# A change to a kernel

A Trainium2 kernel in raw Bass. Each change is traced through the code before it is run; then its result is given, and at the end why.

## The inputs

From the reference program:

~~~python
kernel_name = 'mk_prb_d1_jaxref_r8_bd8a87'
~~~

The reference program's inputs, by name, type and shape:

~~~text
L0_attn_x: float32 [8, 512, 128]
L0_attn_W1q: float32 [128, 128]
L0_attn_b1q: float32 [128]
L0_attn_W2q: float32 [128, 128]
L0_attn_b2q: float32 [128]
L0_attn_W1k: float32 [128, 128]
L0_attn_b1k: float32 [128]
L0_attn_W2k: float32 [128, 128]
L0_attn_b2k: float32 [128]
L0_attn_W1v: float32 [128, 128]
L0_attn_b1v: float32 [128]
L0_attn_W2v: float32 [128, 128]
L0_attn_b2v: float32 [128]
L0_attn_ln_w: float32 [128]
L0_attn_ln_b: float32 [128]
L0_ffn_Ws1: float32 [128, 512]
L0_ffn_bs1: float32 [512]
L0_ffn_Ws2: float32 [256, 128]
L0_ffn_bs2: float32 [128]
L0_ffn_We1: float32 [12, 128, 768]
L0_ffn_be1: float32 [12, 768]
L0_ffn_We2: float32 [12, 384, 128]
L0_ffn_be2: float32 [12, 128]
L0_ffn_Wr: float32 [128, 12]
L0_ffn_br: float32 [12]
~~~

## The kernel

This version passes the check below. Parts that the changes do not touch are left out, as marked.

~~~python
import concourse.bass as bass
from concourse import mybir
from contextlib import ExitStack
P = 128
BATCH, SEQ, D = 8, 512, 128
TOKENS = BATCH * SEQ
TPB = SEQ // P
TILES = TOKENS // P
E, TOP = 12, 2
HS, HR = 2 * D, 3 * D
CS, CR = HS // P, HR // P
SLOTS = 256
SUB = SLOTS // P
EXPERT_TILES = (TOP * TOKENS + E * (SLOTS - 1)) // SLOTS
ALL_SLOTS = EXPERT_TILES * SLOTS
SUBTILES = ALL_SLOTS // P
EPS = 1e-5
INV_SCALE = 1.0 / float(128 * 256) ** 0.5
INV_TAU = 1.0 / 1.5
MASKED = -3.0e38
ASSIGN = TOP * TILES
ET = E * TILES
PAIRS = BATCH // 2
E_PAIRS = EXPERT_TILES // 2
CHUNK = 16
INV_STEPS = ASSIGN // CHUNK
RING = 2
C_ID = 0
C_MASK = C_ID + P
C_BEFORE = C_MASK + SEQ
C_REV = C_BEFORE + P
C_TILE = C_REV + ET
C_IOTA = C_TILE + EXPERT_TILES * E
C_TOKEN = C_IOTA + P
C_ALL = C_TOKEN + ASSIGN
# ... lines 36 to 38 left out
B_ALL = B_S1 + 2 * CS
R_BR = 0
R_B2V = R_BR + E
R_LNW = R_B2V + D
R_LNB = R_LNW + D
R_BS2 = R_LNB + D
R_ALL = R_BS2 + D
W1_ALL = 2 * HR + 2 * CR
W2_ALL = CR * D + D
def block_kernel(nc, x, w1, w2, ws1, ws2, expert1, expert2, wr, consts, bias_cols, bias_rows, out):
    fp32, fp32r, fp16 = mybir.dt.float32, mybir.dt.float32r, mybir.dt.float16
    i32, u32 = mybir.dt.int32, mybir.dt.uint32
    ALU, ACT, AX = mybir.AluOpType, mybir.ActivationFunctionType, mybir.AxisListType
    ds = bass.ds
    x_tiled = x.rearrange("b (t p) d -> p (b t) d", p=P)
    out_tiled = out.rearrange("b (t p) d -> p (b t) d", p=P)
    xn_rows = nc.dram_tensor("xn_rows", [TOKENS, D], fp32, kind="Internal").ap()
    slot_y = nc.dram_tensor("slot_y", [ALL_SLOTS, D], fp32, kind="Internal").ap()
    xn_tiled = xn_rows.rearrange("(t p) d -> p t d", p=P)
    slot_y_tiled = slot_y.rearrange("(t p) d -> p t d", p=P)
    expert1_rows = expert1.rearrange("e p h -> (e p) h")
    expert2_rows = expert2.rearrange("e p h -> (e p) h")
    ctx = ExitStack()
    with ctx:
        def sb(name, shape, dt=fp32):
            return ctx.enter_context(nc.sbuf_tensor(name, shape, dt))
        def sem(name):
            return ctx.enter_context(nc.semaphore(name))
        def sems(*names):
            return [sem(n) for n in names]
# ... lines 69 to 83 left out
        bcol = sb("bcol", [P, B_ALL])
        brow = sb("brow", [P, R_ALL])
        ident = cst[:, C_ID:C_ID + P]
        mask = cst[:, C_MASK:C_MASK + SEQ]
        rev = cst[:, C_REV:C_REV + ET]
        tile_no = cst[:, C_TILE:C_TILE + EXPERT_TILES * E]
        token = cst[:, C_TOKEN:C_TOKEN + ASSIGN]
        before16, ones16, zeros16, iota16 = (sb(n, [P, P], fp16) for n in ("before16", "ones16", "zeros16", "iota16"))
        qbias = sb("qbias", [P, 1])
        lnb_bs2 = sb("lnb_bs2", [P, D])
        half_neg = sb("half_neg", [P, TILES])
        x_stats = sb("x_stats", [P, TILES, 6])
        x_mean, x_rstd, x_shift = (sb(n, [P, TILES]) for n in ("x_mean", "x_rstd", "x_shift"))
        var_eps, diff = sb("var_eps", [P, TILES]), sb("diff", [P, TILES])
        xn_st = sb("xn_st", [P, 2, TPB, D])
        xnT_st = sb("xnT_st", [P, 2, SEQ])
        scratch = sb("scratch", [P, 9 * ET])
        lg, lg2, hit, total, cum, pos, ones_et = (scratch[:, n * ET:(n + 1) * ET] for n in range(7))
        picked = hit
        best = sb("best", [P, TOP, TILES])
        first = sb("first", [P, TILES])
# ... lines 105 to 112 left out
        owner = sb("owner", [P, EXPERT_TILES], i32)
# ... lines 114 to 120 left out
        eact = sT[:, 0, 0:CR, :].rearrange("p c (u s) -> p u c s", u=2)
# ... lines 122 to 128 left out
        e1_sb = scratch[:, 0:2 * W1_ALL].rearrange("p (u n) -> p u n", u=2)
        e1_hi, e1_lo = sb("e1_hi", [P, 2, 2 * HR], fp32r), sb("e1_lo", [P, 2, 2 * HR], fp32r)
        eb1 = sb("eb1", [P, 2, 2 * CR])
        e2_sb = xnT_st
        eb2 = e2_sb[:, :, CR * D:W2_ALL]
        idx_st = sb("idx_st", [P, 2, SUB], u32)
        xs_sb = xn_st[:, :, 0:SUB, :]
        xsT_hi, xsT_lo = sb("xsT_hi", [P, 2, SLOTS], fp32r), sb("xsT_lo", [P, 2, SLOTS], fp32r)
        egate = gate_sb[:, :, 0:SLOTS]
        ys_sb = h_sb[:, 0, :].rearrange("p (u s d) -> p u s d", u=2, d=D)
# ... lines 139 to 142 left out
        bank = [ctx.enter_context(nc.psum_tensor(f"bank{i}", [P, 512], fp32)) for i in range(8)]
# ... lines 144 to 147 left out
        a_xn, a_xn_act, a_tr, a_st, a_hi, a_lo, a_lg = sems("a_xn", "a_xn_act", "a_tr", "a_st", "a_hi", "a_lo", "a_lg")
# ... lines 149 to 153 left out
        e_x, e_w1, e_w2, e_st = (sems(f"{n}0", f"{n}1") for n in ("e_x", "e_w1", "e_w2", "e_st"))
        e_idx, e_tr, e_xhi, e_xlo, e_whi, e_wlo = sems("e_idx", "e_tr", "e_xhi", "e_xlo", "e_whi", "e_wlo")
        e_g, e_a, e_gate, e_act, e_y, e_yev = sems("e_g", "e_a", "e_gate", "e_act", "e_y", "e_yev")
        e_side, wait_holder = sems("e_side", "wait_holder")
        c_k, c_s, c_mask, c_o, c_stat, c_step, c_var, c_rstd, c_shift, c_on = sems(
            "c_k", "c_s", "c_mask", "c_o", "c_stat", "c_step", "c_var", "c_rstd", "c_shift", "c_on")
        d_g, d_a, d_gate, d_act, d_y, d_acc = sems("d_g", "d_a", "d_gate", "d_act", "d_y", "d_acc")
        gathered = sems("gathered0", "gathered1")
        f_idx, f_weight, f_w, f_res, f_scaled, f_y0, f_done, stored = sems(
            "f_idx", "f_weight", "f_w", "f_res", "f_scaled", "f_y0", "f_done", "stored")
        B_ITEMS, D_ITEMS = 3 * BATCH, CS * BATCH
        SIDE_PAIRS = TILES // 2
        QT = TILES // 4
        HALF = TILES // 2
        block = ctx.enter_context(nc.Block())
        @block.sync
        def _(sp):
# ... lines 171 to 176 left out
            sp.dma_start(brow[:, :], bias_rows).then_inc(bias_in, 16)
            sp.dma_start(bcol[:, :], bias_cols).then_inc(bias_in, 16)
            for n in range(3):
                sp.dma_start(w1_sb[:, n * D:(n + 1) * D], w1[n]).then_inc(w_in, 16)
                sp.dma_start(w2_sb[:, n, :], w2[n]).then_inc(w_in, 16)
            sp.dma_start(ws1_sb[:, :], ws1).then_inc(w_in, 16)
            sp.dma_start(ws2_sb[:, :, :], ws2.rearrange("(c p) d -> p c d", p=P)).then_inc(w_in, 16)
            with sp.Fori(0, PAIRS) as i:
                for u in range(2):
                    b = 2 * i + u
                    sp.wait_ge(a_xn, b + 1 + RING)
                    sp.sem_inc(wait_holder, 1)
                    sp.wait_ge(a_xn_act, b + 1)
                    sp.wait_ge(a_keep[u], 16 * i + 16)
                    sp.dma_start(xn_tiled[:, ds(b * TPB, TPB), :], xn_st[:, u, :, :]).then_inc(a_keep[u], 16)
            def load(j, u):
                e = sp.value_load(owner[0:1, ds(j, 1)], min_val=0, max_val=E - 1)
                sp.wait_ge(e_wlo, j + 1)
                sp.sem_inc(wait_holder, 1)
                sp.dma_start(e1_sb[:, u, :], expert1_rows[ds(e * P, P), :]).then_inc(e_w1[u], 16)
                sp.wait_ge(e_yev, j + 1)
                sp.sem_inc(wait_holder, 1)
                sp.dma_start(e2_sb[:, u, :], expert2_rows[ds(e * P, P), :]).then_inc(e_w2[u], 16)
            def store(j, u):
                sp.wait_ge(e_yev, j + 1 + RING)
                sp.dma_start(slot_y_tiled[:, ds(j * SUB, SUB), :], ys_sb[:, u, :, :]).then_inc(e_st[u], 16)
            sp.wait_ge(r_owner, 1)
            sp.wait_ge(a_lo, BATCH + RING)
            load(0, 0)
            load(1, 1)
            with sp.Fori(0, E_PAIRS - 1) as i:
                for u in range(2):
                    load(2 * i + u + 2, u)
                    store(2 * i + u, u)
            load(EXPERT_TILES - 1, 0)
            for j in range(EXPERT_TILES - 3, EXPERT_TILES):
                store(j, j % 2)
            with sp.Fori(0, BATCH) as b:
                sp.wait_ge(f_done, b + 1 + RING)
                sp.dma_start(out_tiled[:, ds(b * TPB, TPB), :], acc[:, ds(b * TPB, TPB), :]).then_inc(stored, 16)
            sp.wait_ge(stored, 16 * BATCH)
        @block.gpsimd
        def _(pool):
            pool.sem_inc(a_lo, RING)
            nc.gpsimd.memset(half_neg[:, :], -0.5).then_inc(set_up, 1)
            nc.gpsimd.memset(ones16[:, :], 1.0).then_inc(set_up, 1)
# ... lines 223 to 225 left out
            for h in range(2):
                at = slice(h * HALF, (h + 1) * HALF)
                pool.wait_ge(a_var, h + 1)
                nc.gpsimd.tensor_tensor(x_rstd[:, at], var_eps[:, at], half_neg[:, at], ALU.pow).then_inc(a_rstd, 1)
            with pool.Fori(0, PAIRS) as i:
                for u in range(2):
                    b = 2 * i + u
                    pool.wait_ge(a_hi, b + 1 + RING)
                    nc.gpsimd.tensor_tensor(xT_lo[:, ds(b * SEQ, SEQ)], xnT_st[:, u, :],
                                            xT_hi[:, ds(b * SEQ, SEQ)].bitcast(fp32), ALU.subtract).then_inc(a_lo, 1)
            pool.wait_ge(w_high, 2)
            nc.gpsimd.tensor_tensor(w1_lo[:, :], w1_sb[:, :], w1_hi[:, :].bitcast(fp32), ALU.subtract).then_inc(w_low, 1)
            nc.gpsimd.tensor_tensor(ws1_lo[:, :], ws1_sb[:, :], ws1_hi[:, :].bitcast(fp32), ALU.subtract).then_inc(w_low, 1)
            def gather_rows(j, u):
                pool.wait_ge(e_tr, j + 1)
                nc.gpsimd.tensor_copy(idx_st[:, u, :], slot_token[:, ds(j * SUB, SUB)]).then_inc(e_idx, 1)
                pool.wait_ge(e_idx, j + 1)
                pool.sem_inc(wait_holder, 1)
                for s in range(SUB):
                    nc.gpsimd.indirect_dma_start(xs_sb[:, u, s, :], None, xn_rows,
                                                 bass.IndirectOffsetOnAxis(ap=idx_st[:, u, s:s + 1], axis=0)).then_inc(e_x[u], 16)
            def prepare(i):
                at = ds(2 * i, 2)
                nc.gpsimd.tensor_tensor(acc[:, at, :], x_all[:, at, :], lnb_bs2[:, :].unsqueeze(1).to_broadcast([P, 2, D]),
                                        ALU.add).then_inc(e_side, 1)
                nc.gpsimd.tensor_tensor(v_all[:, at, :], v_all[:, at, :],
                                        brow[:, R_B2V:R_B2V + D].unsqueeze(1).to_broadcast([P, 2, D]), ALU.add).then_inc(e_side, 1)
# ... lines 253 to 264 left out
            def gather_back(b, u):
                pool.wait_ge(f_done, b + 1)
                nc.gpsimd.tensor_copy(yidx_st[:, u, :, :], slot[:, :, ds(b * TPB, TPB)]).then_inc(f_idx, 1)
                pool.wait_ge(f_idx, b + 1)
                pool.sem_inc(wait_holder, 1)
                for k in range(TOP):
                    for t in range(TPB):
                        nc.gpsimd.indirect_dma_start(y_st[:, u, k, t, :], None, slot_y,
                                                     bass.IndirectOffsetOnAxis(ap=yidx_st[:, u, k, t:t + 1], axis=0)
                                                     ).then_inc(gathered[u], 16)
# ... lines 275 to 282 left out
        def _(act):
            for s in (a_st, a_hi, b_gelu, b_evac, e_xhi, e_gate, c_on, d_gate):
                act.sem_inc(s, RING)
            for h in range(2):
                act.wait_ge(a_shift, h + 1)
                with act.Fori(h * PAIRS // 2, (h + 1) * PAIRS // 2) as i:
# ... lines 289 to 295 left out
                    for u in range(2):
# ... lines 297 to 300 left out
                        nc.scalar.activation(xnT_st[:, u, :], bank[4 + u][:, :], ACT.Copy).then_inc(a_st, 1)
                        nc.scalar.activation(xT_hi[:, ds(b * SEQ, SEQ)], bank[4 + u][:, :], ACT.Copy).then_inc(a_hi, 1)
            act.wait_ge(w_in, 16 * 8)
            nc.scalar.activation(w1_hi[:, :], w1_sb[:, :], ACT.Copy).then_inc(w_high, 1)
            nc.scalar.activation(ws1_hi[:, :], ws1_sb[:, :], ACT.Copy).then_inc(w_high, 1)
            act.wait_ge(bias_in, 48)
            nc.scalar.mul(qbias[:, :], bcol[:, B_2:B_2 + 1], INV_SCALE).then_inc(w_high, 1)
            act.wait_ge(w_high, 3)
            def gelu(m, n, h):
                act.wait_ge(b_h, m + 1)
                act.wait_ge(b_o, m + 1)
                nc.scalar.activation(h_sb[:, h, :], bank[h][:, :], ACT.Gelu, bias=bcol[:, B_1 + n:B_1 + n + 1]).then_inc(b_gelu, 1)
            def evac(m, b, n, h):
                act.wait_ge(b_o, m + 1 + RING)
                if n == 0:
                    nc.scalar.activation(qT_all[:, ds(b * SEQ, SEQ)], bank[2 + h][:, :], ACT.Identity,
                                         bias=qbias[:, :], scale=INV_SCALE).then_inc(b_evac, 1)
                elif n == 1:
                    nc.scalar.activation(kT_all[:, ds(b * SEQ, SEQ)], bank[2 + h][:, :], ACT.Identity,
                                         bias=bcol[:, B_2 + 1:B_2 + 2]).then_inc(b_evac, 1)
                else:
                    nc.scalar.activation(v_all[:, ds(b * TPB, TPB), :],
                                         bank[2 + h][:, :].rearrange("p (t d) -> p t d", d=D), ACT.Copy).then_inc(b_evac, 1)
            def qkv_pair(i):
                for k in range(6):
                    gelu(6 * i + k, k % 3, k % 2)
                    if k:
                        evac(6 * i + k - 1, 2 * i + (k - 1) // 3, (k - 1) % 3, (k - 1) % 2)
                evac(6 * i + 5, 2 * i + 1, 2, 1)
            qkv_pair(0)
            with act.Fori(1, PAIRS) as i:
                qkv_pair(i)
            act.wait_ge(r_gap, 1)
            nc.scalar.activation(ratio[:, :], gap[:, :], ACT.Exp, scale=INV_TAU).then_inc(r_exp, 1)
            THIRD = 2 * HR // CR
            def weight_high(j, u, pair, c):
                if c == 0:
                    act.wait_ge(e_w1[u], 16 * pair + 16)
                    act.wait_ge(e_y, j + 1)
                at = slice(c * THIRD, (c + 1) * THIRD)
                nc.scalar.activation(e1_hi[:, u, at], e1_sb[:, u, at], ACT.Copy).then_inc(e_whi, 1)
            def rows_high(j, u):
                act.wait_ge(e_tr, j + 1 + RING)
                nc.scalar.activation(xsT_hi[:, u, :], bank[2 + u][:, 0:SLOTS], ACT.Copy).then_inc(e_xhi, 1)
            def expert_gates(j, u, next_pair):
                for c in range(CR):
                    m = CR * j + c
                    g = (CR * u + c) % 2
                    act.wait_ge(e_g, m + 1)
                    act.wait_ge(e_act, m + 1)
                    nc.scalar.activation(egate[:, g, :], bank[4 + g][:, 0:SLOTS], ACT.Gelu,
                                         bias=eb1[:, u, CR + c:CR + c + 1]).then_inc(e_gate, 1)
                    if next_pair is not None:
                        weight_high(j + 1, 1 - u, next_pair, c)
                if next_pair is not None:
                    rows_high(j + 1, 1 - u)
            for c in range(CR):
                weight_high(0, 0, 0, c)
            rows_high(0, 0)
            with act.Fori(0, E_PAIRS) as i:
                for u in range(2):
                    expert_gates(2 * i + u, u, i + u)
            expert_gates(EXPERT_TILES - 1, 0, None)
            def y_scale(b, u):
                act.wait_ge(gathered[u], 16 * TOP * TPB * (b // 2 + 1) if isinstance(b, int) else 16 * TOP * TPB * (turn[0] + 1))
                for k in range(TOP):
                    for t in range(TPB):
                        last = nc.scalar.activation(y_st[:, u, k, t, :], y_st[:, u, k, t, :], ACT.Copy,
                                                    scale=weight[:, k, ds(b * TPB + t, 1)])
                last.then_inc(f_scaled, 1)
            turn = [None]
            act.wait_ge(f_weight, 1)
            act.wait_ge(e_st[0], 16 * (EXPERT_TILES - E_PAIRS) + 16)
            act.wait_ge(e_st[1], 16 * E_PAIRS + 16)
            act.wait_ge(e_side, 2 * SIDE_PAIRS)
            with act.Fori(0, PAIRS) as i:
                turn[0] = i
                for u in range(2):
                    b = 2 * i + u
                    act.wait_ge(c_o, b + 1)
                    nc.scalar.activation(kT_st[:, u, :], kT_all[:, ds(b * SEQ, SEQ)], ACT.Copy).then_inc(c_k, 1)
                for k in range(2 * CS):
                    m = 2 * CS * i + k
                    c = k % CS
                    act.wait_ge(d_g, m + 1)
                    act.wait_ge(d_act, m + 1)
                    nc.scalar.activation(gate_sb[:, k % 2, :], bank[4 + k % 2][:, :], ACT.Gelu,
                                         bias=bcol[:, B_S1 + CS + c:B_S1 + CS + c + 1]).then_inc(d_gate, 1)
                    if k == 0:
                        act.wait_ge(c_shift, i + 1)
                        for u in range(2):
                            for t in range(TPB):
                                s = u * TPB + t
                                last = nc.scalar.activation(on_all[:, ds((2 * i + u) * TPB + t, 1), :].rearrange("p a d -> p (a d)"),
                                                            bank[u][:, t * D:(t + 1) * D], ACT.Identity,
                                                            bias=o_shift[:, s:s + 1], scale=o_rstd[:, s:s + 1])
                            last.then_inc(c_on, 1)
                y_scale(2 * i, 0)
                y_scale(2 * i + 1, 1)
        @block.vector
        def _(dve):
            steps = [0]
            def step(ins):
                steps[0] += 1
                ins.then_inc(r_step, 1)
                dve.wait_ge(r_step, steps[0])
            def moments(stats, mean, var, dif, counter, base, made):
                even, odd = stats[:, :, 1], stats[:, :, 4]
                nc.vector.tensor_tensor(mean, even, odd, ALU.add).then_inc(counter, 1)
                nc.vector.tensor_tensor(dif, even, odd, ALU.subtract).then_inc(counter, 1)
                nc.vector.tensor_tensor(var, stats[:, :, 2], stats[:, :, 5], ALU.add).then_inc(counter, 1)
                dve.wait_ge(counter, base + 3)
                nc.vector.tensor_tensor(dif, dif, dif, ALU.mult).then_inc(counter, 1)
                nc.vector.tensor_scalar(var, var, 1.0 / D, EPS, ALU.mult, ALU.add).then_inc(counter, 1)
                nc.vector.tensor_scalar(mean, mean, 0.5, None, ALU.mult).then_inc(counter, 1)
                dve.wait_ge(counter, base + 6)
                nc.vector.scalar_tensor_tensor(var, dif, 0.25, var, ALU.mult, ALU.add).then_inc(made, 1)
            for s in (a_xn, e_act, e_wlo, e_xlo, e_yev, c_mask, d_act, d_acc, f_done):
                dve.sem_inc(s, RING)
            for h in range(2):
                for q in (2 * h, 2 * h + 1):
                    dve.wait_ge(x_in[q], 16)
                    with dve.Fori(q * QT // 2, (q + 1) * QT // 2) as t:
                        for s in range(2):
                            last = nc.vector.bn_stats(x_stats[:, ds(2 * t + s, 1), :].rearrange("p a d -> p (a d)"),
                                                      x_all[:, ds(2 * t + s, 1), :].rearrange("p a d -> p (a d)"))
                        last.then_inc(a_stat, 1)
                dve.wait_ge(a_stat, (h + 1) * HALF // 2)
                at = slice(h * HALF, (h + 1) * HALF)
                moments(x_stats[:, at, :], x_mean[:, at], var_eps[:, at], diff[:, at], a_step, 6 * h, a_var)
            for h in range(2):
                at = slice(h * HALF, (h + 1) * HALF)
                dve.wait_ge(a_rstd, h + 1)
                nc.vector.scalar_tensor_tensor(x_shift[:, at], x_mean[:, at], -1.0, x_rstd[:, at], ALU.mult, ALU.mult).then_inc(a_shift, 1)
                with dve.Fori(h * PAIRS // 2, (h + 1) * PAIRS // 2) as i:
                    for u in range(2):
# ... lines 437 to 439 left out
                        for t in range(TPB - 1):
                            last = nc.vector.tensor_scalar(xn_st[:, u, t, :],
                                                           x_all[:, ds(b * TPB + t, 1), :].rearrange("p a d -> p (a d)"),
                                                           x_mean[:, ds(b * TPB + t, 1)], x_rstd[:, ds(b * TPB + t, 1)],
                                                           ALU.subtract, ALU.mult)
                        last.then_inc(a_xn, 1)
            dve.wait_ge(const_in, 16)
            dve.wait_ge(bias_in, 48)
            nc.vector.tensor_copy(before16[:, :], cst[:, C_BEFORE:C_BEFORE + P]).then_inc(cast, 1)
            nc.vector.tensor_copy(iota16[:, :], cst[:, C_IOTA:C_IOTA + P]).then_inc(cast, 1)
            nc.vector.tensor_tensor(lnb_bs2[:, :], brow[:, R_LNB:R_LNB + D], brow[:, R_BS2:R_BS2 + D], ALU.add).then_inc(cast, 1)
            def et(ap):
                return ap.rearrange("p (e t) -> p e t", t=TILES)
            def te(ap):
                return ap.rearrange("p (e t) -> p t e", t=TILES)
            def over_e(ap):
                return ap.unsqueeze(1).to_broadcast([P, E, TILES])
            def over_t(ap):
                return ap.unsqueeze(2).to_broadcast([P, E, TILES])
# ... lines 459 to 501 left out
            with dve.Fori(0, INV_STEPS // 2) as i:
                for u in range(2):
# ... lines 504 to 511 left out
                    for c in range(CHUNK):
                        last = nc.vector.tensor_scalar(high_token[:, u, c, :], iota16[:, 0:SUBTILES], high_st[:, u, c:c + 1],
                                                       token_st[:, u, c:c + 1], ALU.is_equal, ALU.mult)
                    last.then_inc(i_high, 1)
            step(nc.vector.tensor_tensor(ended[:, :].rearrange("p (j e) -> p j e", e=E),
                                         tile_end[:, :].unsqueeze(1).to_broadcast([P, EXPERT_TILES, E]),
                                         tile_no.rearrange("p (j e) -> p j e", e=E), ALU.is_le))
            step(nc.vector.tensor_reduce(owner_f[:, :], ended[:, :].rearrange("p (j e) -> p j e", e=E), AX.X, ALU.add))
            nc.vector.tensor_scalar(owner[:, :], owner_f[:, :], float(E - 1), None, ALU.min).then_inc(r_owner, 1)
            dve.wait_ge(i_done, 1)
            nc.vector.tensor_scalar(slot_token[:, :], bank[4][:, 0:SUBTILES], float(TOKENS // 2), None, ALU.add).then_inc(i_map, 1)
            dve.wait_ge(r_exp, 1)
            step(nc.vector.tensor_scalar(denom[:, :], ratio[:, :], 1.0, None, ALU.add))
            step(nc.vector.reciprocal(weight[:, 0, :], denom[:, :]))
            nc.vector.tensor_tensor(weight[:, 1, :], ratio[:, :], weight[:, 0, :], ALU.mult).then_inc(f_weight, 1)
            THIRD = 2 * HR // CR
            def weight_low(j, u, c):
                if c == 0:
                    nc.vector.tensor_copy(eb1[:, u, :], e1_sb[:, u, 2 * HR:W1_ALL])
                dve.wait_ge(e_whi, CR * j + c + 1)
                at = slice(c * THIRD, (c + 1) * THIRD)
                ins = nc.vector.tensor_tensor(e1_lo[:, u, at], e1_sb[:, u, at], e1_hi[:, u, at].bitcast(fp32), ALU.subtract)
                if c == CR - 1:
                    ins.then_inc(e_wlo, 1)
            def rows_low(j, u):
                dve.wait_ge(e_xhi, j + 1 + RING)
                nc.vector.tensor_tensor(xsT_lo[:, u, :], bank[2 + u][:, 0:SLOTS], xsT_hi[:, u, :].bitcast(fp32),
                                        ALU.subtract).then_inc(e_xlo, 1)
            def expert_rows(j, u, pair, more):
                for c in range(CR):
                    m = CR * j + c
                    g = (CR * u + c) % 2
                    dve.wait_ge(e_a, m + 1)
                    dve.wait_ge(e_gate, m + 1 + RING)
                    nc.vector.scalar_tensor_tensor(eact[:, u, c, :], bank[6 + g][:, 0:SLOTS], eb1[:, u, c:c + 1],
                                                   egate[:, g, :], ALU.add, ALU.mult).then_inc(e_act, 1)
                    if more:
                        if c == 0:
                            dve.wait_ge(e_w1[1 - u], 16 * (pair + u) + 16)
                        weight_low(j + 1, 1 - u, c)
                if more:
                    rows_low(j + 1, 1 - u)
                dve.wait_ge(e_y, j + 1 + RING)
                dve.wait_ge(e_st[u], 16 * pair + 16)
                for s in range(SUB):
                    last = nc.vector.tensor_tensor(ys_sb[:, u, s, :], bank[s][:, 0:D], eb2[:, u, :], ALU.add)
                last.then_inc(e_yev, 1)
            dve.wait_ge(e_w1[0], 16)
            for c in range(CR):
                weight_low(0, 0, c)
            rows_low(0, 0)
            with dve.Fori(0, E_PAIRS) as i:
                for u in range(2):
                    expert_rows(2 * i + u, u, i, True)
            expert_rows(EXPERT_TILES - 1, 0, E_PAIRS, False)
            def scores_out(i, k):
                u, j = k // TPB, k % TPB
                w = SEQ - j * P
                dve.wait_ge(c_s, 2 * TPB * i + k + 1)
                nc.vector.tensor_tensor(sT[:, u, j, 0:w], bank[2 + k % 2][:, 0:w], mask[:, 0:w], ALU.mult).then_inc(c_mask, 1)
            def row_stats(b, u):
                dve.wait_ge(c_o, b + 1 + RING)
                for t in range(TPB):
                    last = nc.vector.bn_stats(o_stats[:, u * TPB + t, :], bank[u][:, t * D:(t + 1) * D])
                last.then_inc(c_stat, 1)
            def shared_act(i, k):
                m = 2 * CS * i + k
                c = k % CS
                dve.wait_ge(d_a, m + 1)
                dve.wait_ge(d_gate, m + 1 + RING)
                if c == 0:
                    dve.wait_ge(d_y, 2 * i + k // CS + 1)
                nc.vector.scalar_tensor_tensor(act_sb[:, k // CS, c, :], bank[6 + k % 2][:, :], bcol[:, B_S1 + c:B_S1 + c + 1],
                                               gate_sb[:, k % 2, :], ALU.add, ALU.mult).then_inc(d_act, 1)
            def add_attention(b):
                at = ds(b * TPB, TPB)
                dve.wait_ge(c_on, b + 1 + RING)
                nc.vector.tensor_tensor(on_all[:, at, :], on_all[:, at, :],
                                        brow[:, R_LNW:R_LNW + D].unsqueeze(1).to_broadcast([P, TPB, D]), ALU.mult).then_inc(f_w, 1)
                dve.wait_ge(f_w, b + 1)
                nc.vector.tensor_tensor(acc[:, at, :], acc[:, at, :], on_all[:, at, :], ALU.add).then_inc(f_res, 1)
            def add_shared(b, u):
                at = ds(b * TPB, TPB)
                dve.wait_ge(d_y, b + 1 + RING)
                dve.wait_ge(f_res, b + 1)
                nc.vector.tensor_tensor(acc[:, at, :], acc[:, at, :], bank[2 + u][:, :].rearrange("p (t d) -> p t d", d=D),
                                        ALU.add).then_inc(d_acc, 1)
            def add_experts(b, u):
                at = ds(b * TPB, TPB)
                dve.wait_ge(f_scaled, b + 1)
                dve.wait_ge(d_acc, b + 1 + RING)
                nc.vector.tensor_tensor(acc[:, at, :], acc[:, at, :], y_st[:, u, 0, :, :], ALU.add).then_inc(f_y0, 1)
                dve.wait_ge(f_y0, b + 1)
                nc.vector.tensor_tensor(acc[:, at, :], acc[:, at, :], y_st[:, u, 1, :, :], ALU.add).then_inc(f_done, 1)
# ... lines 606 to 629 left out
        def _(pe):
# ... lines 631 to 633 left out
            def split_mm(dst, w_high, w_low, x_high, x_low):
                mm(dst, w_high, x_high, start=True, stop=False)
                mm(dst, w_high, x_low, start=False, stop=False)
                return mm(dst, w_low, x_high, start=False, stop=True)
# ... lines 638 to 655 left out
            def hidden(m, b, n, h):
                pe.wait_ge(b_gelu, m + 1)
                split_mm(bank[h][:, :], w1_hi[:, n * D:(n + 1) * D], w1_lo[:, n * D:(n + 1) * D],
                         xT_hi[:, ds(b * SEQ, SEQ)], xT_lo[:, ds(b * SEQ, SEQ)]).then_inc(b_h, 1)
            def second(m, n, h):
                pe.wait_ge(b_gelu, m + 1 + RING)
                pe.wait_ge(b_evac, m + 1)
                if n < 2:
                    mm(bank[2 + h][:, :], w2_sb[:, n, :], h_sb[:, h, :], start=True, stop=True).then_inc(b_o, 1)
                else:
                    for t in range(TPB):
                        last = mm(bank[2 + h][:, t * D:(t + 1) * D], h_sb[:, h, t * P:(t + 1) * P], w2_sb[:, n, :],
                                  start=True, stop=True)
                    last.then_inc(b_o, 1)
            def qkv_pair(i):
                for k in range(6):
                    hidden(6 * i + k, 2 * i + k // 3, k % 3, k % 2)
                    if k:
                        second(6 * i + k - 1, (k - 1) % 3, (k - 1) % 2)
                second(6 * i + 5, 2, 1)
# ... lines 676 to 680 left out
            pe.wait_ge(set_up, 4)
            mm(bank[6][:, 0:ET], before16[:, :], taken[:, :], start=True, stop=True).then_inc(r_rank, 1)
            mm(bank[7][:, 0:ET], ones16[:, :], taken[:, :], start=True, stop=True).then_inc(r_rank, 1)
            with pe.Fori(1, PAIRS) as i:
                qkv_pair(i)
            mm(bank[4][:, 0:SUBTILES], zeros16[:, :], zeros16[:, 0:SUBTILES], start=True, stop=False)
            with pe.Fori(0, INV_STEPS // 2) as i:
                for u in range(2):
                    pe.wait_ge(i_high, 2 * i + u + 1)
                    for c in range(CHUNK):
                        last = mm(bank[4][:, 0:SUBTILES], low_hot[:, u, c, :], high_token[:, u, c, :], start=False, stop=False)
                    last.then_inc(i_mm, 1)
            mm(bank[4][:, 0:SUBTILES], zeros16[:, :], zeros16[:, 0:SUBTILES], start=False, stop=True).then_inc(i_done, 1)
            def slot_transposes(j, u, pair):
                pe.wait_ge(e_x[u], 16 * SUB * pair + 16 * SUB)
                pe.wait_ge(e_xlo, j + 1)
                for s in range(SUB):
                    last = nc.tensor.transpose(bank[2 + u][:, s * P:(s + 1) * P], xs_sb[:, u, s, :], ident)
                last.then_inc(e_tr, 1)
            def expert(j, u, pair, more):
                pe.wait_ge(e_wlo, j + 1 + RING)
                pe.wait_ge(e_xlo, j + 1 + RING)
                for c in range(CR):
                    m = CR * j + c
                    g = (CR * u + c) % 2
                    pe.wait_ge(e_gate, m + 1)
                    at = slice(HR + c * P, HR + (c + 1) * P)
                    split_mm(bank[4 + g][:, 0:SLOTS], e1_hi[:, u, at], e1_lo[:, u, at], xsT_hi[:, u, :], xsT_lo[:, u, :]).then_inc(e_g, 1)
                    pe.wait_ge(e_act, m + 1)
                    at = slice(c * P, (c + 1) * P)
                    split_mm(bank[6 + g][:, 0:SLOTS], e1_hi[:, u, at], e1_lo[:, u, at], xsT_hi[:, u, :], xsT_lo[:, u, :]).then_inc(e_a, 1)
                if more:
                    slot_transposes(j + 1, 1 - u, pair + u)
                pe.wait_ge(e_w2[u], 16 * pair + 16)
                pe.wait_ge(e_yev, j + 2)
                for c in range(CR):
                    pe.wait_ge(e_act, CR * j + c + 1 + RING)
                    for s in range(SUB):
                        last = mm(bank[s][:, 0:D], eact[:, u, c, s * P:(s + 1) * P], e2_sb[:, u, c * D:(c + 1) * D],
                                  start=(c == 0), stop=(c == CR - 1))
                last.then_inc(e_y, 1)
            pe.wait_ge(b_evac, B_ITEMS + RING)
            pe.wait_ge(i_map, 1)
            slot_transposes(0, 0, 0)
            with pe.Fori(0, E_PAIRS) as i:
                for u in range(2):
                    expert(2 * i + u, u, i, True)
            expert(EXPERT_TILES - 1, 0, E_PAIRS, False)
            def scores(i, k):
                u, j = k // TPB, k % TPB
                b = 2 * i + u
                if j == 0:
                    pe.wait_ge(c_k, b + 1)
                pe.wait_ge(c_mask, 2 * TPB * i + k + 1)
                mm(bank[2 + k % 2][:, 0:SEQ - j * P], kT_st[:, u, j * P:(j + 1) * P],
                   qT_all[:, ds(b * SEQ + j * P, SEQ - j * P)], start=True, stop=True).then_inc(c_s, 1)
            def attend(i, u):
                b = 2 * i + u
                pe.wait_ge(c_mask, 2 * TPB * i + TPB * (u + 1) + RING)
                pe.wait_ge(c_on, b + 1)
                for t in range(TPB):
                    for j in range(t + 1):
                        last = mm(bank[u][:, t * D:(t + 1) * D], sT[:, u, j, (t - j) * P:(t - j + 1) * P],
                                  v_all[:, ds(b * TPB + j, 1), :].rearrange("p a d -> p (a d)"), start=(j == 0), stop=(j == t))
                last.then_inc(c_o, 1)
            def shared_up(i, k):
                m = 2 * CS * i + k
                c = k % CS
                at = ds((2 * i + k // CS) * SEQ, SEQ)
                pe.wait_ge(d_gate, m + 1)
                cols = slice(HS + c * P, HS + (c + 1) * P)
                split_mm(bank[4 + k % 2][:, :], ws1_hi[:, cols], ws1_lo[:, cols], xT_hi[:, at], xT_lo[:, at]).then_inc(d_g, 1)
                pe.wait_ge(d_act, m + 1)
                cols = slice(c * P, (c + 1) * P)
                split_mm(bank[6 + k % 2][:, :], ws1_hi[:, cols], ws1_lo[:, cols], xT_hi[:, at], xT_lo[:, at]).then_inc(d_a, 1)
            def shared_down(i, u):
                pe.wait_ge(d_act, 2 * CS * i + CS * (u + 1) + RING)
                pe.wait_ge(c_mask, 2 * TPB * (i + 1) + RING)
                for t in range(TPB):
                    for c in range(CS):
                        last = mm(bank[2 + u][:, t * D:(t + 1) * D], act_sb[:, u, c, t * P:(t + 1) * P], ws2_sb[:, c, :],
                                  start=(c == 0), stop=(c == CS - 1))
                last.then_inc(d_y, 1)
            pe.wait_ge(e_yev, EXPERT_TILES + RING)
            pe.wait_ge(e_side, 2 * SIDE_PAIRS)
            with pe.Fori(0, PAIRS) as i:
                pe.wait_ge(d_acc, 2 * i + RING)
                for k in range(TPB + 2):
                    scores(i, k)
# ... lines 770 to 779 left out
def kernel(**inputs):
# ... lines 781 to 783 left out
    def a(name):
        return np.ascontiguousarray(inputs["L0_" + name])
# ... lines 786 to 789 left out
    c[:, C_MASK:C_MASK + P] = col >= row
    c[:, C_BEFORE:C_BEFORE + P] = row < col
    c[:, C_REV:C_REV + ET] = np.repeat(E - np.arange(E), TILES)
    c[:, C_TILE:C_IOTA] = np.repeat(np.arange(EXPERT_TILES), E)
    c[:, C_IOTA:C_TOKEN] = col
    c[:, C_TOKEN:C_ALL] = np.tile(np.arange(TILES), TOP)[None, :] * P + row - TOKENS // 2
    cols = [a(f"attn_b1{n}") for n in "qkv"] + [a("attn_b2q"), a("attn_b2k")]
    cols = np.concatenate([np.stack(cols), a("ffn_bs1").reshape(-1, P)])
    rows = np.concatenate([a("ffn_br"), a("attn_b2v"), a("attn_ln_w"), a("attn_ln_b"), a("ffn_bs2")])
    be1 = a("ffn_be1").reshape(E, 2 * CR, P).transpose(0, 2, 1)
    we2 = a("ffn_We2").reshape(E, CR, P, D).transpose(0, 2, 1, 3).reshape(E, P, CR * D)
    be2 = np.broadcast_to(a("ffn_be2")[:, None, :], (E, P, D))
    arrays = {
        "x": a("attn_x"), "w1": np.stack([a(f"attn_W1{n}") for n in "qkv"]), "w2": np.stack([a(f"attn_W2{n}") for n in "qkv"]),
        "ws1": a("ffn_Ws1"), "ws2": a("ffn_Ws2"), "expert1": np.concatenate([a("ffn_We1"), be1], axis=2),
        "expert2": np.concatenate([we2, be2], axis=2), "wr": a("ffn_Wr"), "consts": c,
        "bias_cols": np.ascontiguousarray(cols.T), "bias_rows": np.ascontiguousarray(np.broadcast_to(rows[None, :], (P, rows.size))),
    }
    nc = bacc.Bacc("TRN2", target_bir_lowering=False, num_devices=1)
    args = [nc.dram_tensor(f"in_{n}", v.shape, mybir.dt.from_np(v.dtype), kind="ExternalInput").ap() for n, v in arrays.items()]
    out = nc.dram_tensor("out_0", (BATCH, SEQ, D), mybir.dt.float32, kind="ExternalOutput").ap()
    block_kernel(nc, *args, out)
    r = run_bass_kernel_spmd(nc, [{f"in_{n}": v for n, v in arrays.items()}], core_ids=[0])
    return r.results[0]["out_0"]
~~~

## The check

Each version is built for the chip and then run in the instruction-level simulator with its race detector on. The run must end, and the outputs must be finite and agree with the reference within bounds. A version can fail by a data race, a semaphore race, a deadlock, NaN or inf, wrong values, a read of memory that it has not written, or a refusal by the build. The simulator fills memory that was never written with NaN and refuses most reads of bytes that still belong to an earlier tile.

## Change 1, to the kernel above

~~~diff
--- before.py
+++ after.py
@@ -92,6 +92,7 @@
         qbias = sb("qbias", [P, 1])
         lnb_bs2 = sb("lnb_bs2", [P, D])
         half_neg = sb("half_neg", [P, TILES])
+        table_in = sb("table_in", [P, 1])
         x_stats = sb("x_stats", [P, TILES, 6])
         x_mean, x_rstd, x_shift = (sb(n, [P, TILES]) for n in ("x_mean", "x_rstd", "x_shift"))
         var_eps, diff = sb("var_eps", [P, TILES]), sb("diff", [P, TILES])
@@ -189,27 +190,40 @@
                     sp.wait_ge(a_xn_act, b + 1)
                     sp.wait_ge(a_keep[u], 16 * i + 16)
                     sp.dma_start(xn_tiled[:, ds(b * TPB, TPB), :], xn_st[:, u, :, :]).then_inc(a_keep[u], 16)
-            def load(j, u):
-                e = sp.value_load(owner[0:1, ds(j, 1)], min_val=0, max_val=E - 1)
-                sp.wait_ge(e_wlo, j + 1)
+            def owner_rows(j):
+                return ds(sp.value_load(owner[0:1, ds(j, 1)], min_val=0, max_val=E - 1) * P, P)
+            def load_first(j, u):
+                rows = owner_rows(j)
+                sp.wait_ge(e_wlo, CR * (j + 1))
                 sp.sem_inc(wait_holder, 1)
-                sp.dma_start(e1_sb[:, u, :], expert1_rows[ds(e * P, P), :]).then_inc(e_w1[u], 16)
+                sp.dma_start(e1_sb[:, u, :], expert1_rows[rows, :]).then_inc(e_w1[u], 16)
+            def load_second(j, u):
+                rows = owner_rows(j)
                 sp.wait_ge(e_yev, j + 1)
                 sp.sem_inc(wait_holder, 1)
-                sp.dma_start(e2_sb[:, u, :], expert2_rows[ds(e * P, P), :]).then_inc(e_w2[u], 16)
+                sp.dma_start(e2_sb[:, u, :], expert2_rows[rows, :]).then_inc(e_w2[u], 16)
             def store(j, u):
                 sp.wait_ge(e_yev, j + 1 + RING)
                 sp.dma_start(slot_y_tiled[:, ds(j * SUB, SUB), :], ys_sb[:, u, :, :]).then_inc(e_st[u], 16)
             sp.wait_ge(r_owner, 1)
+            load_first(0, 0)
+            load_first(1, 1)
             sp.wait_ge(a_lo, BATCH + RING)
-            load(0, 0)
-            load(1, 1)
-            with sp.Fori(0, E_PAIRS - 1) as i:
-                for u in range(2):
-                    load(2 * i + u + 2, u)
-                    store(2 * i + u, u)
-            load(EXPERT_TILES - 1, 0)
+            load_second(0, 0)
+            load_second(1, 1)
+            load_first(2, 0)
+            with sp.Fori(0, (EXPERT_TILES - 4) // 2) as i:
+                for u in range(2):
+                    j = 2 * i + 2 + u
+                    load_second(j, u)
+                    store(j - 2, u)
+                    load_first(j + 1, 1 - u)
             for j in range(EXPERT_TILES - 3, EXPERT_TILES):
+                load_second(j, j % 2)
+                store(j - 2, j % 2)
+                if j + 1 < EXPERT_TILES:
+                    load_first(j + 1, (j + 1) % 2)
+            for j in range(EXPERT_TILES - 2, EXPERT_TILES):
                 store(j, j % 2)
             with sp.Fori(0, BATCH) as b:
                 sp.wait_ge(f_done, b + 1 + RING)
@@ -332,12 +346,11 @@
                 qkv_pair(i)
             act.wait_ge(r_gap, 1)
             nc.scalar.activation(ratio[:, :], gap[:, :], ACT.Exp, scale=INV_TAU).then_inc(r_exp, 1)
-            THIRD = 2 * HR // CR
+            nc.scalar.activation(table_in[:, :], bcol[:, 0:1], ACT.Gelu)
             def weight_high(j, u, pair, c):
                 if c == 0:
                     act.wait_ge(e_w1[u], 16 * pair + 16)
-                    act.wait_ge(e_y, j + 1)
-                at = slice(c * THIRD, (c + 1) * THIRD)
+                at = slice(c * 2 * P, (c + 1) * 2 * P)
                 nc.scalar.activation(e1_hi[:, u, at], e1_sb[:, u, at], ACT.Copy).then_inc(e_whi, 1)
             def rows_high(j, u):
                 act.wait_ge(e_tr, j + 1 + RING)
@@ -351,15 +364,17 @@
                     nc.scalar.activation(egate[:, g, :], bank[4 + g][:, 0:SLOTS], ACT.Gelu,
                                          bias=eb1[:, u, CR + c:CR + c + 1]).then_inc(e_gate, 1)
                     if next_pair is not None:
+                        if c == 1:
+                            rows_high(j + 1, 1 - u)
                         weight_high(j + 1, 1 - u, next_pair, c)
-                if next_pair is not None:
-                    rows_high(j + 1, 1 - u)
             for c in range(CR):
                 weight_high(0, 0, 0, c)
             rows_high(0, 0)
-            with act.Fori(0, E_PAIRS) as i:
-                for u in range(2):
-                    expert_gates(2 * i + u, u, i + u)
+            expert_gates(0, 0, 0)
+            with act.Fori(0, E_PAIRS - 1) as i:
+                expert_gates(2 * i + 1, 1, i + 1)
+                expert_gates(2 * i + 2, 0, i + 1)
+            expert_gates(EXPERT_TILES - 2, 1, E_PAIRS)
             expert_gates(EXPERT_TILES - 1, 0, None)
             def y_scale(b, u):
                 act.wait_ge(gathered[u], 16 * TOP * TPB * (b // 2 + 1) if isinstance(b, int) else 16 * TOP * TPB * (turn[0] + 1))
@@ -415,8 +430,9 @@
                 nc.vector.tensor_scalar(mean, mean, 0.5, None, ALU.mult).then_inc(counter, 1)
                 dve.wait_ge(counter, base + 6)
                 nc.vector.scalar_tensor_tensor(var, dif, 0.25, var, ALU.mult, ALU.add).then_inc(made, 1)
-            for s in (a_xn, e_act, e_wlo, e_xlo, e_yev, c_mask, d_act, d_acc, f_done):
+            for s in (a_xn, e_act, e_xlo, e_yev, c_mask, d_act, d_acc, f_done):
                 dve.sem_inc(s, RING)
+            dve.sem_inc(e_wlo, RING * CR)
             for h in range(2):
                 for q in (2 * h, 2 * h + 1):
                     dve.wait_ge(x_in[q], 16)
@@ -524,20 +540,19 @@
             step(nc.vector.tensor_scalar(denom[:, :], ratio[:, :], 1.0, None, ALU.add))
             step(nc.vector.reciprocal(weight[:, 0, :], denom[:, :]))
             nc.vector.tensor_tensor(weight[:, 1, :], ratio[:, :], weight[:, 0, :], ALU.mult).then_inc(f_weight, 1)
-            THIRD = 2 * HR // CR
-            def weight_low(j, u, c):
+            def weight_low(j, u, pair, c):
                 if c == 0:
+                    dve.wait_ge(e_w1[u], 16 * pair + 16)
                     nc.vector.tensor_copy(eb1[:, u, :], e1_sb[:, u, 2 * HR:W1_ALL])
                 dve.wait_ge(e_whi, CR * j + c + 1)
-                at = slice(c * THIRD, (c + 1) * THIRD)
-                ins = nc.vector.tensor_tensor(e1_lo[:, u, at], e1_sb[:, u, at], e1_hi[:, u, at].bitcast(fp32), ALU.subtract)
-                if c == CR - 1:
-                    ins.then_inc(e_wlo, 1)
+                at = slice(c * 2 * P, (c + 1) * 2 * P)
+                nc.vector.tensor_tensor(e1_lo[:, u, at], e1_sb[:, u, at], e1_hi[:, u, at].bitcast(fp32),
+                                        ALU.subtract).then_inc(e_wlo, 1)
             def rows_low(j, u):
                 dve.wait_ge(e_xhi, j + 1 + RING)
                 nc.vector.tensor_tensor(xsT_lo[:, u, :], bank[2 + u][:, 0:SLOTS], xsT_hi[:, u, :].bitcast(fp32),
                                         ALU.subtract).then_inc(e_xlo, 1)
-            def expert_rows(j, u, pair, more):
+            def expert_act(j, u, next_pair):
                 for c in range(CR):
                     m = CR * j + c
                     g = (CR * u + c) % 2
@@ -545,25 +560,32 @@
                     dve.wait_ge(e_gate, m + 1 + RING)
                     nc.vector.scalar_tensor_tensor(eact[:, u, c, :], bank[6 + g][:, 0:SLOTS], eb1[:, u, c:c + 1],
                                                    egate[:, g, :], ALU.add, ALU.mult).then_inc(e_act, 1)
-                    if more:
+                    if next_pair is not None:
+                        if c == 1:
+                            rows_low(j + 1, 1 - u)
                         if c == 0:
-                            dve.wait_ge(e_w1[1 - u], 16 * (pair + u) + 16)
-                        weight_low(j + 1, 1 - u, c)
-                if more:
-                    rows_low(j + 1, 1 - u)
+                            dve.wait_ge(e_act, CR * j + RING)
+                        weight_low(j + 1, 1 - u, next_pair, c)
+            def expert_rows(j, u, pair):
                 dve.wait_ge(e_y, j + 1 + RING)
                 dve.wait_ge(e_st[u], 16 * pair + 16)
                 for s in range(SUB):
-                    last = nc.vector.tensor_tensor(ys_sb[:, u, s, :], bank[s][:, 0:D], eb2[:, u, :], ALU.add)
+                    last = nc.vector.tensor_tensor(ys_sb[:, u, s, :], bank[u][:, s * D:(s + 1) * D], eb2[:, u, :], ALU.add)
                 last.then_inc(e_yev, 1)
-            dve.wait_ge(e_w1[0], 16)
             for c in range(CR):
-                weight_low(0, 0, c)
+                weight_low(0, 0, 0, c)
             rows_low(0, 0)
-            with dve.Fori(0, E_PAIRS) as i:
-                for u in range(2):
-                    expert_rows(2 * i + u, u, i, True)
-            expert_rows(EXPERT_TILES - 1, 0, E_PAIRS, False)
+            expert_act(0, 0, 0)
+            with dve.Fori(0, E_PAIRS - 1) as i:
+                expert_act(2 * i + 1, 1, i + 1)
+                expert_rows(2 * i, 0, i)
+                expert_act(2 * i + 2, 0, i + 1)
+                expert_rows(2 * i + 1, 1, i)
+            expert_act(EXPERT_TILES - 2, 1, E_PAIRS)
+            expert_rows(EXPERT_TILES - 3, 0, E_PAIRS - 1)
+            expert_act(EXPERT_TILES - 1, 0, None)
+            expert_rows(EXPERT_TILES - 2, 1, E_PAIRS - 1)
+            expert_rows(EXPERT_TILES - 1, 0, E_PAIRS)
             def scores_out(i, k):
                 u, j = k // TPB, k % TPB
                 w = SEQ - j * P
@@ -697,35 +719,46 @@
                 for s in range(SUB):
                     last = nc.tensor.transpose(bank[2 + u][:, s * P:(s + 1) * P], xs_sb[:, u, s, :], ident)
                 last.then_inc(e_tr, 1)
-            def expert(j, u, pair, more):
-                pe.wait_ge(e_wlo, j + 1 + RING)
-                pe.wait_ge(e_xlo, j + 1 + RING)
+            def expert_up(j, u, c):
+                m = CR * j + c
+                g = (CR * u + c) % 2
+                if c == 0:
+                    pe.wait_ge(e_xlo, j + 1 + RING)
+                pe.wait_ge(e_wlo, m + 1 + RING * CR)
+                pe.wait_ge(e_gate, m + 1)
+                at = slice((2 * c + 1) * P, (2 * c + 2) * P)
+                split_mm(bank[4 + g][:, 0:SLOTS], e1_hi[:, u, at], e1_lo[:, u, at], xsT_hi[:, u, :], xsT_lo[:, u, :]).then_inc(e_g, 1)
+                pe.wait_ge(e_act, m + 1)
+                at = slice(2 * c * P, (2 * c + 1) * P)
+                split_mm(bank[6 + g][:, 0:SLOTS], e1_hi[:, u, at], e1_lo[:, u, at], xsT_hi[:, u, :], xsT_lo[:, u, :]).then_inc(e_a, 1)
+            def expert_down(j, u, pair, c):
+                if c == 0:
+                    pe.wait_ge(e_w2[u], 16 * pair + 16)
+                    pe.wait_ge(e_yev, j + 1)
+                pe.wait_ge(e_act, CR * j + c + 1 + RING)
+                for s in range(SUB):
+                    last = mm(bank[u][:, s * D:(s + 1) * D], eact[:, u, c, s * P:(s + 1) * P], e2_sb[:, u, c * D:(c + 1) * D],
+                              start=(c == 0 and s == 0), stop=(c == CR - 1 and s == SUB - 1))
+                if c == CR - 1:
+                    last.then_inc(e_y, 1)
+            def expert(j, u, before_pair, next_pair):
                 for c in range(CR):
-                    m = CR * j + c
-                    g = (CR * u + c) % 2
-                    pe.wait_ge(e_gate, m + 1)
-                    at = slice(HR + c * P, HR + (c + 1) * P)
-                    split_mm(bank[4 + g][:, 0:SLOTS], e1_hi[:, u, at], e1_lo[:, u, at], xsT_hi[:, u, :], xsT_lo[:, u, :]).then_inc(e_g, 1)
-                    pe.wait_ge(e_act, m + 1)
-                    at = slice(c * P, (c + 1) * P)
-                    split_mm(bank[6 + g][:, 0:SLOTS], e1_hi[:, u, at], e1_lo[:, u, at], xsT_hi[:, u, :], xsT_lo[:, u, :]).then_inc(e_a, 1)
-                if more:
-                    slot_transposes(j + 1, 1 - u, pair + u)
-                pe.wait_ge(e_w2[u], 16 * pair + 16)
-                pe.wait_ge(e_yev, j + 2)
-                for c in range(CR):
-                    pe.wait_ge(e_act, CR * j + c + 1 + RING)
-                    for s in range(SUB):
-                        last = mm(bank[s][:, 0:D], eact[:, u, c, s * P:(s + 1) * P], e2_sb[:, u, c * D:(c + 1) * D],
-                                  start=(c == 0), stop=(c == CR - 1))
-                last.then_inc(e_y, 1)
+                    expert_up(j, u, c)
+                    if c == 1 and next_pair is not None:
+                        slot_transposes(j + 1, 1 - u, next_pair)
+                    if before_pair is not None:
+                        expert_down(j - 1, 1 - u, before_pair, c)
             pe.wait_ge(b_evac, B_ITEMS + RING)
             pe.wait_ge(i_map, 1)
             slot_transposes(0, 0, 0)
-            with pe.Fori(0, E_PAIRS) as i:
-                for u in range(2):
-                    expert(2 * i + u, u, i, True)
-            expert(EXPERT_TILES - 1, 0, E_PAIRS, False)
+            expert(0, 0, None, 0)
+            with pe.Fori(0, E_PAIRS - 1) as i:
+                expert(2 * i + 1, 1, i, i + 1)
+                expert(2 * i + 2, 0, i, i + 1)
+            expert(EXPERT_TILES - 2, 1, E_PAIRS - 1, E_PAIRS)
+            expert(EXPERT_TILES - 1, 0, E_PAIRS - 1, None)
+            for c in range(CR):
+                expert_down(EXPERT_TILES - 1, 0, E_PAIRS, c)
             def scores(i, k):
                 u, j = k // TPB, k % TPB
                 b = 2 * i + u
@@ -796,12 +829,13 @@
     cols = [a(f"attn_b1{n}") for n in "qkv"] + [a("attn_b2q"), a("attn_b2k")]
     cols = np.concatenate([np.stack(cols), a("ffn_bs1").reshape(-1, P)])
     rows = np.concatenate([a("ffn_br"), a("attn_b2v"), a("attn_ln_w"), a("attn_ln_b"), a("ffn_bs2")])
+    we1 = a("ffn_We1").reshape(E, P, 2, CR, P).transpose(0, 1, 3, 2, 4).reshape(E, P, 2 * HR)
     be1 = a("ffn_be1").reshape(E, 2 * CR, P).transpose(0, 2, 1)
     we2 = a("ffn_We2").reshape(E, CR, P, D).transpose(0, 2, 1, 3).reshape(E, P, CR * D)
     be2 = np.broadcast_to(a("ffn_be2")[:, None, :], (E, P, D))
     arrays = {
         "x": a("attn_x"), "w1": np.stack([a(f"attn_W1{n}") for n in "qkv"]), "w2": np.stack([a(f"attn_W2{n}") for n in "qkv"]),
-        "ws1": a("ffn_Ws1"), "ws2": a("ffn_Ws2"), "expert1": np.concatenate([a("ffn_We1"), be1], axis=2),
+        "ws1": a("ffn_Ws1"), "ws2": a("ffn_Ws2"), "expert1": np.concatenate([we1, be1], axis=2),
         "expert2": np.concatenate([we2, be2], axis=2), "wr": a("ffn_Wr"), "consts": c,
         "bias_cols": np.ascontiguousarray(cols.T), "bias_rows": np.ascontiguousarray(np.broadcast_to(rows[None, :], (P, rows.size))),
     }
~~~

### Trace

1. Hunks in order.
- `table_in` [P, 1] added.
- SP: `load` split into `load_first` (`e1_sb`, `e_wlo`, `e_w1`) and `load_second` (`e2_sb`, `e_yev`, `e_w2`); `load_first(0,0)`, `(1,1)` moved above the `a_lo` wait; loops reshaped.
- ACT: a Gelu into `table_in`; `act.wait_ge(e_y, j + 1)` removed from `weight_high`; `rows_high` moved to c == 1; loop peeled.
- DVE: `e_wlo` preload becomes `RING * CR`, one increment per chunk; `expert_rows` split; reads `bank[u]` columns `s * D`; new `e_act` wait.
- PE: `expert_up`, `expert_down`; transposes at c == 1; down of tile j−1 interleaved into tile j; new start flags.
- Host: `we1` interleaved.

2. Constants: CR = 3, SUB = 2, EXPERT_TILES = (8192 + 3060) // 256 = 43, E_PAIRS = 21. `2 * P` = 256 equals the old THIRD.

3. SP coverage. `Fori(0, 19)` gives j = 2..39: second loads 2..39, stores 0..37, first loads 3..40. The tail j = 40, 41, 42 gives second loads 40..42, stores 38..40, first loads 41, 42; the last loop stores 41, 42. Every tile appears once, with parity j % 2. `e_st[0]` gets 22 stores and `e_st[1]` 21, as before.

4. `e_wlo` = 6 + chunks finished. `load_first(j)` waits for 3j + 3, that is all chunks through tile j−2: j = 0 needs 3, j = 1 needs 6, j = 2 needs 9, j = 42 needs 129 (tile 40). Each subtract waited on `e_whi` for its chunk, so the ACT reads of `e1_sb[:, u]` are covered. PE waits `m + 7`, chunk m itself.

5. Early first loads into `scratch`. `e1_sb` spans 1548 of the routing scratch columns. `r_owner` is raised by DVE after the routing `step` chain; those lines are left out. The `a_lo` wait guarded `e2_sb = xnT_st`, and it still precedes `load_second(0, 0)`.

6. Removed `e_y` wait: can ACT overwrite `e1_hi[:, u]` while PE reads tile j−2? `weight_high(j, c=0)` follows gate (j−1, 0), which waited `e_g >= 3(j−1) + 1`. That increment sits on a matmul issued after all up matmuls of tile j−2. The Trainium skill, TensorE page, states that matmuls start and end in program order. For j = 0 and 1 no PE reader exists. `e1_lo` is closed the same way through `e_a`.

7. `eb1[:, 1-u]` rewrite for tile j+1. ACT's last read, gate (j−1, 2), precedes gate (j, 0) in the count DVE waits on (`e_gate >= m + 3`). DVE's own reads are closed by `dve.wait_ge(e_act, CR * j + RING)`: 3j acts finished, all of tile j−1. Readers: ACT gate (j+1, 0) waits `e_g`, behind PE's `e_wlo` wait on the subtract that follows the copy on DVE.

8. Moved `rows_high`/`rows_low`. The transposes into `bank[2 + (1-u)]` wait `e_xlo >= j + 2`, rows_low through tile j−1, the previous user of that bank, which itself waited `e_xhi`. `rows_high(j+1)` waits `e_tr >= j + 4`, those transposes, which follow up(j, 1) on PE and so every read of `xsT_hi[:, 1-u]` by tile j−1. The ACT and DVE reads of the bank are serialised by `e_xhi`. The preload of `e_tr` is in left-out lines.

9. `eact[:, u, c]` reuse. Act (j, c) overwrites what down(j−2, c) read. Down(j−2) is issued inside `expert(j-1)`, before up(j, c), whose `e_a` DVE waits on. In-order completion closes it.

10. `expert_down` accumulation. Both s groups share `bank[u]`, columns 0:128 and 128:256. Only (c=0, s=0) has start. The Trainium skill, PSUM page, says start clears the written bits over the whole bank on the written quadrants, so (c=0, s=1) finds its bits clear and overwrites; later chunks add. The interleaved up matmuls start on banks 4–7, and transposes on 2–3, so nothing clears `bank[u]` midway. This is the page's first working idiom, with disjoint columns.

11. `bank[u]` handoff. Down(j) waits `e_yev >= j + 1`: rows through tile j−2, the previous reader of that bank. Rows(j) waits `e_y >= j + 3`; with the preload of 2 implied by the unchanged wait, this is down(j) complete. For j = 0, bank 0's QKV use is behind `b_evac`. `load_second(j)` waits the same `e_yev` count, which covers both PE's reads of `e2_sb` and `eb2`.

12. Pair numbers. PE loop i = 0: down(0) pair 0, `e_w2[0] >= 16`; down(1) pair 0. i = 19: down(38) pair 19, down(39) pair 19. Tail: down(40) pair 20, down(41) pair 20, down(42) pair 21, 352 = 22 loads. Transposes: tile 1 pair 0, 2 and 3 pair 1, tile 42 pair 21. ACT and DVE `next_pair` agree: tile 2i+2 and 2i+3 both use i+1. Rows(40) pair 20, rows(41) pair 20, rows(42) pair 21.

13. Cycle through SP? Order: second(j), store(j−2), first(j+1). The first two need rows(j−2), which DVE issues after act(j−1); act(j−1) needs first(j), already issued one trip earlier. First(j+1) needs weight_low(j−1), in act(j−2). Rows(j−2) needs down(j−2) inside `expert(j-1)`, and store(j−4), both earlier. Act(j) then waits `e_w1` for first(j+1), which is free to issue. No cycle at j = 2, 20 or 42.

14. Cycle inside a tile? ACT at c = 1 waits for transposes(j+1), which follow up(j, 1). The second half of up(j, 1) needs `e_act >= 3j + 2`, acts through (j−1, 2). Up(j, 2) needs act (j, 0) only. Down(j−1, c) needs tile j−1's acts. DVE's `rows_low` at c = 1 needs only that ACT step. The transposes need the gather of tile j+1; of the work of other engines, `gather_rows(j+1)` waits only for transposes(j−1). Its calling order with `prepare` is left out.

15. Semaphore slack on DMA counters. `load_first(j+2)` cannot issue before weight_low(j) ends, which follows both waits on `e_w1[u]` for tile j. `load_second(j+2)` follows rows(j), after PE's `e_w2` wait. One transfer per slot is in flight.

16. Layout. `we1` column (c·2 + h)·128: h = 0 was columns 0:HR, the linear half into bank 6+g, now `2 * c * P`; h = 1 is the gate half, `(2 * c + 1) * P`. Chunk c of 256 holds both. Biases are unchanged.

17. Added Gelu. It reads `bcol[:, 0:1]`, loaded before `act.wait_ge(bias_in, 48)`, and writes a tile nobody reads. Its neighbours write `ratio` and `e1_hi`. SBUF operands are legal on ScalarE.

18. Weighing. No fault follows from the printed lines. The riskiest new access is the shared accumulation in `bank[u]`, closed by `start=(c == 0 and s == 0)` and `pe.wait_ge(e_yev, j + 1)`; next is the `e1_hi` overwrite, closed by `act.wait_ge(e_g, m + 1)`, and the early load into `scratch`, behind `r_owner`. The version is expected to pass, with a data race the likeliest alternative.

Verdict before the run: it passes the check (chance of passing: 72 in 100).

### Result

The version passed the check.

## Why change 1 passed

A near version failed with a data race:

~~~text
PsumBankConflict: PSUM bank conflict (core 0): Activation READ(bank5) and the earlier PE WRITE(bank5) both use PSUM bank 5, partitions 0-31, and nothing orders them: the earlier instruction is PE instruction #268 and engine Activation is only synchronized with PE instructions through #263.
Prior Instruction I-2622 :  PE Matmult out=[dt.float32@bank5_set+384:[[512, 128], [1, 128]]] in=[dt.float32@cst_set:[[1860, 128], [1, 128]], dt.float32@xn_st_set+640:[[1024, 128], [1, 128]]] start_tensor_calc=True stop_tensor_calc=True is_transpose=True tile_size=(128, 128) tile_position=(0, 0)  update:S[e_tr]++1
[cut]
~~~

From that version to this one (the hunks that bear on the fault; one other is left out):

~~~diff
--- before.py
+++ after.py
@@ -355,5 +355,5 @@
             def rows_high(j, u):
                 act.wait_ge(e_tr, j + 1 + RING)
-                nc.scalar.activation(xsT_hi[:, u, :], bank[4 + u][:, SLOTS:2 * SLOTS], ACT.Copy).then_inc(e_xhi, 1)
+                nc.scalar.activation(xsT_hi[:, u, :], bank[2 + u][:, 0:SLOTS], ACT.Copy).then_inc(e_xhi, 1)
             def expert_gates(j, u, next_pair):
                 for c in range(CR):
@@ -551,5 +551,5 @@
             def rows_low(j, u):
                 dve.wait_ge(e_xhi, j + 1 + RING)
-                nc.vector.tensor_tensor(xsT_lo[:, u, :], bank[4 + u][:, SLOTS:2 * SLOTS], xsT_hi[:, u, :].bitcast(fp32),
+                nc.vector.tensor_tensor(xsT_lo[:, u, :], bank[2 + u][:, 0:SLOTS], xsT_hi[:, u, :].bitcast(fp32),
                                         ALU.subtract).then_inc(e_xlo, 1)
             def expert_act(j, u, next_pair):
@@ -569,5 +571,5 @@
                 dve.wait_ge(e_st[u], 16 * pair + 16)
                 for s in range(SUB):
-                    last = nc.vector.tensor_tensor(ys_sb[:, u, s, :], bank[2 * u + s][:, 0:D], eb2[:, u, :], ALU.add)
+                    last = nc.vector.tensor_tensor(ys_sb[:, u, s, :], bank[u][:, s * D:(s + 1) * D], eb2[:, u, :], ALU.add)
                 last.then_inc(e_yev, 1)
             for c in range(CR):
@@ -716,5 +718,5 @@
                 pe.wait_ge(e_xlo, j + 1)
                 for s in range(SUB):
-                    last = nc.tensor.transpose(bank[4 + u][:, SLOTS + s * P:SLOTS + (s + 1) * P], xs_sb[:, u, s, :], ident)
+                    last = nc.tensor.transpose(bank[2 + u][:, s * P:(s + 1) * P], xs_sb[:, u, s, :], ident)
                 last.then_inc(e_tr, 1)
             def expert_up(j, u, c):
@@ -736,6 +738,6 @@
                 pe.wait_ge(e_act, CR * j + c + 1 + RING)
                 for s in range(SUB):
-                    last = mm(bank[2 * u + s][:, 0:D], eact[:, u, c, s * P:(s + 1) * P], e2_sb[:, u, c * D:(c + 1) * D],
-                              start=(c == 0), stop=(c == CR - 1))
+                    last = mm(bank[u][:, s * D:(s + 1) * D], eact[:, u, c, s * P:(s + 1) * P], e2_sb[:, u, c * D:(c + 1) * D],
+                              start=(c == 0 and s == 0), stop=(c == CR - 1 and s == SUB - 1))
                 if c == CR - 1:
                     last.then_inc(e_y, 1)
~~~

The tightest place is PSUM allocation once tile j+1's transposes move to c == 1, into the middle of tile j's gate work. The deciding rule comes from the Trainium skill, "PSUM — Partial Sum Buffer": two engines on one bank and quadrant collide even on disjoint columns, so the guard goes by bank.

The near version gave the down matmuls `bank[2 * u + s]`, banks 0 to 3, and put the transposes in `bank[4 + u][:, SLOTS + s * P:...]`, banks the gates also use. I-2622 writes bank5 at +384 = 256 + 128: u = 1, s = 1, likely tile 1. The ACT reader is likely gate (0, 1), with g = 1. Its only wait on a PE count is `e_g >= 2`, raised by the gate matmuls issued before those transposes; three matmuls into `bank[6 + g]` and two transposes follow, which matches the gap from #263 to #268.

This version keeps the transposes in `bank[2 + u]`, where the expert phase's ACT read waits `e_tr` and the DVE read waits `e_xhi`. Banks 2 and 3 are free because both s groups share `bank[u][:, s * D:(s + 1) * D]`. `start=(c == 0 and s == 0)` keeps that sum right: by the same page a second start would clear the first group's bits (not run). `pe.wait_ge(e_yev, j + 1)` orders reuse after DVE's read.

On a chip. No chip run of this version is shown, and a pass in the simulator leaves that open.

The trace in hindsight. Steps 8, 10 and 11 decided it. Step 14's count holds: m + 1 = 3j + 2, minus the preload of 2, gives 3j acts, through (j−1, 2). Steps 5, 8, 11 and 14 leaned on left-out lines (routing chain, `e_tr` and `e_y` preloads, order of gather calls); the simulator pass settles those for the check only. The trace did not test why the transposes need banks apart from the gates.

To carry over. When a change moves a PE write earlier in a pipelined loop, list every ACT and DVE access to that PSUM bank, whatever its columns, and find the wait that orders each against the write. Where two accumulation groups that are open at once are packed into one bank and quadrant to free other banks, check that only the first matmul issued there carries start.
